# A change to a kernel

A Trainium2 kernel in raw Bass. Each change is traced through the code before it is run; then its result is given, and at the end why.

## The inputs

From the reference program:

~~~python
kernel_name = 'mk_vit_tower_d1_tok_img1024_r4_73d1cf'
~~~

The reference program's inputs, by name, type and shape:

~~~text
x: float32 [16, 3, 256, 256]
L0_tok_scharr: float32 [2, 1, 3, 3]
L0_attn_w_qkv: float32 [3072, 256]
L0_attn_w_out: float32 [256, 1024]
L0_ffn_sim_matrix: float32 [256, 16]
L0_ffn_gates: float32 [16]
L0_ffn_q_proj: float32 [16, 256, 128]
L0_ffn_k_proj: float32 [16, 256, 128]
L0_ffn_v_proj: float32 [16, 256, 128]
L0_ffn_o_proj: float32 [16, 128, 256]
~~~

## The kernel

This version passes the check below. Parts that the changes do not touch are left out, as marked.

~~~python
from contextlib import ExitStack
import numpy as np
import concourse.bass as bass
from concourse import mybir
F32 = mybir.dt.float32
F32R = mybir.dt.float32r
U32 = mybir.dt.uint32
ALU = mybir.AluOpType
ACT = mybir.ActivationFunctionType
AX_X = mybir.AxisListType.X
P = 128
IMAGES, CHANNELS, ROWS, COLS = 16, 3, 256, 256
TT = ROWS // P
CT = COLS // P
HEADS, HEAD_DIM, WINDOW = 16, 64, 64
HALF = HEAD_DIM // 2
PAIRS = HEADS // 2
GROUPS = HEADS // 4
BLOCKS = ROWS // WINDOW
KEYS = 2 * WINDOW
GROUP_COLS = 3 * 4 * HEAD_DIM
RAW_SLOTS = 5
MOVES = 8
GRAY = (0.2989, 0.587, 0.114)
LN_EPS, RMS_EPS = 1e-5, 1e-6
MASKED = -1e9
EXCLUDED = 1e29
EXPERTS, EXPERT_DIM = 16, 128
EXPERT_COLS = 3 * EXPERT_DIM
SCORE_SCALE = float(EXPERT_DIM) ** -0.5
def positive(eng, sem, count):
    if isinstance(count, int) and count <= 0:
        return
    eng.wait_ge(sem, count)
def shape_constants():
# ... lines 36 to 38 left out
    cos, sin = np.tile(cos, (4, 1)), np.tile(sin, (4, 1))
# ... lines 40 to 58 left out
    return {"rope": np.stack([rope_q, rope_k], 1).reshape(P, 2, 3, ROWS), "mask": mask, "row": row,
            "edge": edge, "identity": np.eye(P, dtype=np.float32),
            "numbers": np.tile(np.arange(EXPERTS, dtype=np.float32), (P, 1))}
# ... lines 62 to 68 left out
    (part, (step, two), inner) = ap.ap
    return bass.AP(tensor=ap.tensor, offset=ap.offset + step, ap=[list(part), [-step, two], list(inner)])
def build(nc, x, scharr, scharr_last, w_qkv, w_out, sim, gates, w_moe, w_moe_out, rope, mask, row, edge, identity, numbers, out,
          stop_after_a=False):
    with ExitStack() as ctx:
        def sem(name):
            return ctx.enter_context(nc.semaphore(name))
        def sb(name, shape, dt=F32, scope=ctx):
            return scope.enter_context(nc.sbuf_tensor(name, shape, dt))
        bank = [ctx.enter_context(nc.psum_tensor(f"bank{i}", [P, 512], F32)) for i in range(8)]
        h_all = sb("h_all", [P, IMAGES * TT, COLS])
        ident = sb("ident", [P, P])
        minus_half = sb("minus_half", [P, TT])
        carrier = sb("carrier", [P, 1])
# ... lines 83 to 169 left out
        stored = sem("stored")
        TAPS, CONSTS = 5, 3
        CHUNKS = CT * GROUPS + PAIRS // 2
# ... lines 173 to 185 left out
        def bodies(eng, body):
            body(0, True, True)
            with eng.Fori(1, IMAGES - 2) as n:
                body(n, True, True)
            body(IMAGES - 2, True, False)
            body(IMAGES - 1, False, False)
# ... lines 192 to 246 left out
            def body(n, project, edges, load):
                for g in range(GROUPS):
                    if edges and g == 0:
                        load_halo(n + 2)
                    if project:
                        move_rotated(n + 1, g)
                        move_values(n + 1, g)
# ... lines 254 to 293 left out
            def body(n, project, edges, load):
                for p in range(PAIRS):
                    if project:
                        rotate(n + 1, p // 2, p % 2)
                    if project or p < PAIRS - 1:
                        normalise(n, p + 1)
                    if edges and p == 2:
                        add_edges(n + 2)
                    if edges and p == 4:
                        inverse_root(n + 2)
# ... lines 304 to 322 left out
            def split_x(f):
                act.wait_ge(xt_done, f + 1)
                positive(act, v_done, GROUPS * f)
                nc.scalar.activation(x_hi[:, :, :], misc_bank[:, :].rearrange("p (t c) -> p t c", t=CT),
                                     ACT.Copy).then_inc(x_hi_done, 1)
# ... lines 328 to 424 left out
            def layer_norm(f):
                dve.wait_ge(rstd_done, f + 1)
                positive(dve, xt_done, f)
                for t in range(TT):
                    last = nc.vector.tensor_scalar(xn[:, t:t + 1, :], h_all[:, bass.ds(f * TT + t, 1), :],
                                                   moments[:, t, 0:1], rstd[:, t:t + 1],
                                                   ALU.subtract, ALU.mult)
                last.then_inc(xn_done, 1)
            def split_x(f):
                dve.wait_ge(x_hi_done, f + 1)
                nc.vector.tensor_tensor(x_lo[:, :, :], misc_bank[:, :].rearrange("p (t c) -> p t c", t=CT),
                                        x_hi[:, :, :].bitcast(F32), ALU.subtract).then_inc(x_lo_done, 1)
# ... lines 437 to 564 left out
            def transpose_x(f):
                pe.wait_ge(xn_done, f + 1)
                for ct in range(CT):
                    for t in range(TT):
                        last = nc.tensor.transpose(misc_bank[:, ct * ROWS + t * P:ct * ROWS + (t + 1) * P],
                                                   xn[:, t, ct * P:(ct + 1) * P], ident[:, :])
                last.then_inc(xt_done, 1)
# ... lines 572 to 700 left out
        b_ = lambda name, shape, dt=F32: sb(name, shape, dt)
# ... lines 702 to 705 left out
        raw = b_("raw", [P, 2, 4 * COLS])
# ... lines 707 to 711 left out
        m_stats = b_("m_stats", [P, TT, 6])
        m_moments = b_("m_moments", [P, TT, 2])
        m_spread = b_("m_spread", [P, TT])
        m_rstd = b_("m_rstd", [P, TT])
        m_square = b_("m_square", [P, TT])
        m_rnorm = b_("m_rnorm", [P, TT])
        m_xn = b_("m_xn", [P, TT, COLS])
        m_x = b_("m_x", [P, CT, ROWS])
        mx_hi = b_("mx_hi", [P, CT, ROWS], F32R)
        mx_lo = b_("mx_lo", [P, CT, ROWS], F32R)
# ... lines 722 to 730 left out
        share = b_("share", [P, 3, TT, EXPERTS])
        share_n = b_("share_n", [P, TT, EXPERTS])
        part = b_("part", [P, TT, EXPERT_COLS])
        qkv = b_("qkv", [P, TT, EXPERT_COLS])
        qkt = b_("qkt", [P, 2, ROWS])
        m_bias = b_("m_bias", [P, 2, TT])
        m_prob = b_("m_prob", [P, TT, ROWS])
        m_total = b_("m_total", [P, TT])
        m_inv = b_("m_inv", [P, TT])
        m_prob_t = b_("m_prob_t", [P, TT, ROWS])
        mo_t_hi = b_("mo_t_hi", [P, ROWS], F32R)
        mo_t_lo = b_("mo_t_lo", [P, ROWS], F32R)
        out_part = b_("out_part", [P, TT, COLS])
        result = b_("result", [P, TT, COLS])
        chunk_bank = bank[0:4]
        down_bank = bank[4:6]
        turn_bank, attn_bank = bank[6], bank[7]
        logit_ps = turn_bank[:, 0:TT * EXPERTS].rearrange("p (t e) -> p t e", t=TT)
        STEPS = EXPERTS * TT
        DOWNS = EXPERTS // 2 * TT
        M_CHUNKS = EXPERTS + EXPERTS // 4
        m_const_loaded = sem("m_const_loaded")
        m_raw_loaded = [sem(f"m_raw_loaded{i}") for i in range(2)]
        ones_set = sem("ones_set")
        m_hi_ready = sem("m_hi_ready")
        m_lo_ready = sem("m_lo_ready")
# ... lines 757 to 763 left out
        norm_step = sem("norm_step")
        m_spread_done = sem("m_spread_done")
        m_rstd_done = sem("m_rstd_done")
        m_square_done = sem("m_square_done")
        m_rnorm_done = sem("m_rnorm_done")
        m_xn_done = sem("m_xn_done")
        m_xt_done = sem("m_xt_done")
        m_x_done = sem("m_x_done")
        mx_hi_done = sem("mx_hi_done")
        mx_lo_done = sem("mx_lo_done")
# ... lines 774 to 779 left out
        shifted = sem("shifted")
        step_done = sem("step_done")
# ... lines 782 to 794 left out
        mo_lo_done = sem("mo_lo_done")
        down_done = sem("down_done")
        down_step = sem("down_step")
        def m_chunk(n):
            slot = raw[:, n % 2, :]
            if n < EXPERTS:
                view = slot[:, 0:CT * EXPERT_COLS].rearrange("p (a c) -> p a c", a=CT)
                return w_moe[:, n, :, :], view, me_hi[:, n, :, :], me_lo[:, n, :, :]
            e = 4 * (n - EXPERTS)
            return (w_moe_out[:, e:e + 4, :], slot.rearrange("p (a c) -> p a c", a=4),
                    mo_hi[:, e:e + 4, :], mo_lo[:, e:e + 4, :])
        @block.sync
        def _(sp):
            sp.wait_ge(resid_done, IMAGES)
            sp.dma_start(sim_t[:, :, :], sim.rearrange("(a p) e -> p a e", p=P)).then_inc(m_const_loaded, 16)
            sp.dma_start(gate_t[:, :], gates.partition_broadcast(P)).then_inc(m_const_loaded, 16)
            sp.dma_start(expert_no[:, :], numbers).then_inc(m_const_loaded, 16)
            for n in range(M_CHUNKS):
                if n >= 2:
                    sp.wait_ge(m_hi_ready, n - 1)
                    sp.wait_ge(m_lo_ready, n - 1)
                src, slot, _, _ = m_chunk(n)
                sp.dma_start(slot, src).then_inc(m_raw_loaded[n % 2], 16)
        @block.gpsimd
        def _(pool):
            pool.wait_ge(resid_done, IMAGES)
            nc.gpsimd.memset(ones[:, :], 1.0).then_inc(ones_set, 1)
            def roots(f):
                pool.wait_ge(m_spread_done, f + 1)
# ... lines 824 to 831 left out
            def body(b, project, front):
                if front:
                    roots(b + 2)
                pool.wait_ge(down_step, 2 * DOWNS * (b + 1))
                pool.dma_start(out[b].rearrange("(t p) c -> p t c", p=P), result[:, :, :]).then_inc(stored, 16)
            bodies(pool, body)
            pool.wait_ge(stored, 16 * IMAGES)
        @block.scalar
        def _(act):
            def evacuate_x(f):
                act.wait_ge(m_xt_done, f + 1)
                positive(act, logits_done, f)
                positive(act, mx_lo_done, f)
                nc.scalar.activation(m_x[:, :, :], turn_bank[:, :].rearrange("p (a c) -> p a c", a=CT),
                                     ACT.Copy).then_inc(m_x_done, 1)
            def split_x(f):
                positive(act, step_done, STEPS * f)
                act.wait_ge(m_x_done, f + 1)
                nc.scalar.activation(mx_hi[:, :, :], m_x[:, :, :], ACT.Copy).then_inc(mx_hi_done, 1)
            def router_exponent(f):
                act.wait_ge(router_in, f + 1)
                nc.scalar.activation(active[:, :, :], gated[:, :, :], ACT.Exp).then_inc(router_exp, 1)
            act.wait_ge(resid_done, IMAGES)
            act.wait_ge(m_const_loaded, 48)
            nc.scalar.activation(gate_t[:, :], gate_t[:, :], ACT.Exp, scale=-1.0).then_inc(gate_exp, 1)
            for n in range(M_CHUNKS):
                act.wait_ge(m_raw_loaded[n % 2], 16 * (n // 2 + 1))
                _, slot, hi, _ = m_chunk(n)
                nc.scalar.activation(hi, slot, ACT.Copy).then_inc(m_hi_ready, 1)
                if n == 2:
                    evacuate_x(0)
                    split_x(0)
                if n == 4:
                    router_exponent(0)
            evacuate_x(1)
            router_exponent(1)
            split_x(1)
            def body(b, project, front):
                act.wait_ge(qk_turned, b + 1)
                positive(act, m_scores, b)
                nc.scalar.activation(qkt[:, :, :], turn_bank[:, :].rearrange("p (a c) -> p a c", a=2),
                                     ACT.Copy).then_inc(qkt_done, 1)
                act.wait_ge(m_bias_done, b + 1)
                positive(act, m_turned, b)
                for t in range(TT):
                    last = nc.scalar.activation(m_prob[:, t, :], attn_bank[:, t * ROWS:(t + 1) * ROWS], ACT.Exp,
                                                bias=m_bias[:, 1, t:t + 1], scale=SCORE_SCALE,
                                                accum_out=m_total[:, t:t + 1])
                last.then_inc(m_exp, 1)
                act.wait_ge(m_turned, b + 1)
                nc.scalar.activation(m_prob_t[:, :, :], attn_bank[:, :].rearrange("p (a c) -> p a c", a=TT),
                                     ACT.Copy).then_inc(m_prob_t_done, 1)
                act.wait_ge(mixed, b + 1)
                positive(act, down_done, DOWNS * b)
                nc.scalar.activation(mo_t_hi[:, :], attn_bank[:, 0:ROWS], ACT.Copy).then_inc(mo_hi_done, 1)
                if front:
                    evacuate_x(b + 2)
                    router_exponent(b + 2)
                    split_x(b + 2)
            bodies(act, body)
        @block.vector
        def _(dve):
            def statistics(f):
                for t in range(TT):
                    last = nc.vector.bn_stats(m_stats[:, t, :], h_all[:, bass.ds(f * TT + t, 1), :])
                last.then_inc(norm_step, 1)
                dve.wait_ge(norm_step, 4 * f + 1)
                positive(dve, m_rnorm_done, f)
                nc.vector.memset(carrier[:, :], 0.0)
                for t in range(TT):
                    last = nc.vector.bn_aggr(m_moments[:, t, :], m_stats[:, t, :])
                last.then_inc(norm_step, 1)
                dve.wait_ge(norm_step, 4 * f + 2)
                nc.vector.tensor_scalar(m_spread[:, :], m_moments[:, :, 1], LN_EPS, None, ALU.add)\
                    .then_inc(m_spread_done, 1)
            def layer_norm(f):
                dve.wait_ge(m_rstd_done, f + 1)
                nc.vector.tensor_tensor(m_square[:, :], m_rstd[:, :], m_rstd[:, :], ALU.mult).then_inc(norm_step, 1)
                positive(dve, m_xt_done, f)
                for t in range(TT):
                    last = nc.vector.tensor_scalar(m_xn[:, t:t + 1, :], h_all[:, bass.ds(f * TT + t, 1), :],
                                                   m_moments[:, t, 0:1], m_rstd[:, t:t + 1],
                                                   ALU.subtract, ALU.mult)
                last.then_inc(m_xn_done, 1)
                dve.wait_ge(norm_step, 4 * f + 3)
                nc.vector.tensor_tensor(m_square[:, :], m_square[:, :], m_moments[:, :, 1], ALU.mult)\
                    .then_inc(norm_step, 1)
                dve.wait_ge(norm_step, 4 * f + 4)
                nc.vector.tensor_scalar(m_square[:, :], m_square[:, :], float(COLS), 1e-24, ALU.mult, ALU.max)\
                    .then_inc(m_square_done, 1)
            def split_x(f):
                dve.wait_ge(mx_hi_done, f + 1)
                nc.vector.tensor_tensor(mx_lo[:, :, :], m_x[:, :, :], mx_hi[:, :, :].bitcast(F32), ALU.subtract)\
                    .then_inc(mx_lo_done, 1)
            ROUTER_STEPS = 12
            def router(f, section):
                base = ROUTER_STEPS * f
                def after(step):
                    dve.wait_ge(router_step, base + step)
                if section == 0:
                    dve.wait_ge(logits_done, f + 1)
                    dve.wait_ge(m_rnorm_done, f + 1)
                    for t in range(TT):
                        last = nc.vector.scalar_tensor_tensor(
                            out=logit[:, t, :], in0=logit_ps[:, t, :], scalar=m_rnorm[:, t:t + 1],
                            in1=gate_t[:, :], op0=ALU.mult, op1=ALU.subtract)
                    last.then_inc(logits_read, 1)
                    dve.wait_ge(logits_read, f + 1)
                    nc.vector.tensor_scalar(active[:, :, :], logit[:, :, :], 0.0, None, ALU.is_gt)\
                        .then_inc(router_step, 1)
                    for t in range(TT):
                        last = nc.vector.max(top[:, t, :], logit[:, t, :])
                    last.then_inc(router_step, 1)
                    after(2)
                    nc.vector.tensor_reduce(row_stat[:, :], active[:, :, :], AX_X, ALU.max)\
                        .then_inc(router_step, 1)
                    for t in range(TT):
                        last = nc.vector.max_index(top_at[:, t, :], top[:, t, :], logit[:, t, :])
                    last.then_inc(router_step, 1)
                    after(4)
                    nc.vector.tensor_copy(top_no[:, :, :], top_at[:, :, 0:2]).then_inc(router_step, 1)
                    nc.vector.tensor_scalar(idle[:, :], row_stat[:, :], 0.0, None, ALU.is_equal)\
                        .then_inc(router_step, 1)
                    after(5)
                    for t in range(TT):
                        last = nc.vector.tensor_scalar(fallback[:, t, :], expert_no[:, :], top_no[:, t, 0:1], None,
                                                       ALU.is_equal)
                    last.then_inc(router_step, 1)
                    after(7)
                    for t in range(TT):
                        last = nc.vector.scalar_tensor_tensor(
                            out=fallback[:, t, :], in0=expert_no[:, :], scalar=top_no[:, t, 1:2],
                            in1=fallback[:, t, :], op0=ALU.is_equal, op1=ALU.max)
                    last.then_inc(router_step, 1)
                    nc.vector.tensor_scalar(gated[:, :, :], logit[:, :, :], 0.0, None, ALU.max)
                    after(8)
                    for t in range(TT):
                        last = nc.vector.scalar_tensor_tensor(
                            out=active[:, t, :], in0=fallback[:, t, :], scalar=idle[:, t:t + 1],
                            in1=active[:, t, :], op0=ALU.mult, op1=ALU.max)
                    last.then_inc(router_step, 1)
                    after(9)
                    nc.vector.tensor_scalar(fallback[:, :, :], active[:, :, :], 1.0, EXCLUDED, ALU.subtract,
                                            ALU.mult).then_inc(router_step, 1)
                    after(10)
                    nc.vector.tensor_tensor(gated[:, :, :], gated[:, :, :], fallback[:, :, :], ALU.add)\
                        .then_inc(router_step, 1)
                    after(11)
                    nc.vector.tensor_reduce(row_stat[:, :], gated[:, :, :], AX_X, ALU.max)\
                        .then_inc(router_step, 1)
                    after(12)
                    nc.vector.tensor_tensor(gated[:, :, :], gated[:, :, :],
                                            row_stat[:, :].unsqueeze(2).to_broadcast([P, TT, EXPERTS]),
                                            ALU.subtract).then_inc(router_in, 1)
                else:
                    dve.wait_ge(router_exp, f + 1)
                    nc.vector.tensor_reduce(row_stat[:, :], active[:, :, :], AX_X, ALU.add).then_inc(share_step, 1)
                    dve.wait_ge(share_step, 3 * f + 1)
                    nc.vector.reciprocal(idle[:, :], row_stat[:, :]).then_inc(share_step, 1)
                    dve.wait_ge(share_step, 3 * f + 2)
                    nc.vector.tensor_tensor(share[:, 2, :, :], active[:, :, :],
                                            idle[:, :].unsqueeze(2).to_broadcast([P, TT, EXPERTS]),
                                            ALU.mult).then_inc(share_step, 1)
            def shift_shares(f):
                dve.wait_ge(share_step, 3 * f + 3)
                positive(dve, combined, STEPS * f)
                if not (isinstance(f, int) and f == 0):
                    nc.vector.tensor_copy(share[:, 0, :, :], share[:, 1, :, :]).then_inc(shifted, 1)
                    dve.wait_ge(shifted, 2 * f)
                    nc.vector.tensor_copy(share[:, 1, :, :], share[:, 2, :, :]).then_inc(shifted, 1)
                else:
                    nc.vector.tensor_copy(share[:, 1, :, :], share[:, 2, :, :]).then_inc(shifted, 1)
                dve.wait_ge(shifted, 2 * f + 1)
            def combine(m, k):
                e, t = k // TT, k % TT
                done = STEPS * m + k
                dve.wait_ge(step_done, done + 1)
                src = chunk_bank[k % 4][:, 0:EXPERT_COLS]
                by = share[:, 1, t, e:e + 1]
                if e == 0:
                    nc.vector.tensor_scalar(part[:, t, :], src, by, None, ALU.mult).then_inc(combined, 1)
                    return
                dve.wait_ge(combined, done - 1)
                if e == EXPERTS - 1:
                    positive(dve, mixed, m)
                nc.vector.scalar_tensor_tensor(out=(qkv if e == EXPERTS - 1 else part)[:, t, :], in0=src, scalar=by,
                                               in1=part[:, t, :], op0=ALU.mult, op1=ALU.add).then_inc(combined, 1)
# ... lines 1019 to 1036 left out
            def add_down(b, j):
                t = j % TT
                dve.wait_ge(down_done, DOWNS * b + j + 1)
                if j == 0:
                    dve.wait_ge(share_n_done, b + 1)
                for i in range(2):
                    e = 2 * (j // TT) + i
                    at = 2 * DOWNS * b + 2 * j + i
                    if e == 0:
                        before = h_all[:, bass.ds(b * TT + t, 1), :]
                    else:
                        before = out_part[:, t:t + 1, :]
                        dve.wait_ge(down_step, at if i else at - 2)
                    last_e = e == EXPERTS - 1
                    if last_e and t == 0:
                        positive(dve, stored, 16 * b)
                    ins = nc.vector.scalar_tensor_tensor(
                        out=(result if last_e else out_part)[:, t:t + 1, :],
                        in0=down_bank[j % 2][:, i * COLS:(i + 1) * COLS].unsqueeze(1),
                        scalar=share_n[:, t, e:e + 1], in1=before, op0=ALU.mult, op1=ALU.add)
                    ins.then_inc(down_step, 1)
            statistics(0)
            layer_norm(0)
            dve.wait_ge(gate_exp, 1)
            nc.vector.tensor_scalar(gate_t[:, :], gate_t[:, :], 1.0, None, ALU.add).then_inc(setup_step, 1)
            dve.wait_ge(setup_step, 1)
            nc.vector.reciprocal(gate_t[:, :], gate_t[:, :]).then_inc(setup_step, 1)
            nc.vector.tensor_tensor(sim_sq[:, :, :], sim_t[:, :, :], sim_t[:, :, :], ALU.mult).then_inc(sim_squared, 1)
            dve.wait_ge(sim_summed_ps, 1)
            nc.vector.tensor_scalar(sim_sq[:, 1, :], attn_bank[:, 0:EXPERTS], 1e-24, None, ALU.max)\
                .then_inc(sim_summed, 1)
            dve.wait_ge(sim_root, 1)
            nc.vector.tensor_tensor(sim_t[:, :, :], sim_t[:, :, :],
                                    sim_sq[:, 0:1, :].to_broadcast([P, CT, EXPERTS]), ALU.mult).then_inc(sim_ready, 1)
            dve.wait_ge(setup_step, 2)
            for n in range(EXPERTS):
                dve.wait_ge(m_hi_ready, n + 1)
                _, slot, hi, lo = m_chunk(n)
                nc.vector.tensor_tensor(lo, slot, hi.bitcast(F32), ALU.subtract).then_inc(m_lo_ready, 1)
                if n == 2:
                    split_x(0)
                    router(0, 0)
                if n == 4:
                    router(0, 1)
                    shift_shares(0)
                if n >= 5:
                    for k in range(TT * (n - 5), TT * (n - 4)):
                        combine(0, k)
            for k in range(TT * (EXPERTS - 5), STEPS):
                combine(0, k)
            for n in range(EXPERTS, M_CHUNKS):
                dve.wait_ge(m_hi_ready, n + 1)
                _, slot, hi, lo = m_chunk(n)
                nc.vector.tensor_tensor(lo, slot, hi.bitcast(F32), ALU.subtract).then_inc(m_lo_ready, 1)
            statistics(1)
            layer_norm(1)
            router(1, 0)
            router(1, 1)
            shift_shares(1)
            split_x(1)
            def body(b, project, front):
                for k in range(STEPS):
                    if project:
                        combine(b + 1, k)
                    if k == 3:
                        attention_max(b)
                    if k == 6:
                        normalise_shares(b)
                    if k == 11:
                        split_mixed(b)
                    if front and k == 8:
                        statistics(b + 2)
                    if front and k == 12:
                        layer_norm(b + 2)
                    if front and k == 21:
                        router(b + 2, 0)
                    if front and k == 26:
                        router(b + 2, 1)
                    if 13 <= k < 27:
                        add_down(b, k - 13)
                if front:
                    shift_shares(b + 2)
                    split_x(b + 2)
                elif project:
                    nc.vector.tensor_copy(share[:, 0, :, :], share[:, 1, :, :]).then_inc(shifted, 1)
                    dve.wait_ge(shifted, 2 * (b + 2))
                for j in range(DOWNS - 2, DOWNS):
                    add_down(b, j)
            bodies(dve, body)
        @block.tensor
        def _(pe):
            def transpose_x(f):
                pe.wait_ge(m_xn_done, f + 1)
                positive(pe, qkt_done, f - 1)
                for ct in range(CT):
                    for t in range(TT):
                        last = nc.tensor.transpose(turn_bank[:, ct * ROWS + t * P:ct * ROWS + (t + 1) * P],
                                                   m_xn[:, t, ct * P:(ct + 1) * P], ident[:, :])
                last.then_inc(m_xt_done, 1)
            def logits(f):
                pe.wait_ge(m_x_done, f + 1)
                if isinstance(f, int) and f == 0:
                    pe.wait_ge(sim_ready, 1)
                for t in range(TT):
                    for ct in range(CT):
                        last = nc.tensor.matmul(logit_ps[:, t, :], m_x[:, ct, t * P:(t + 1) * P], sim_t[:, ct, :],
                                                start=(ct == 0), stop=(ct == CT - 1))
                last.then_inc(logits_done, 1)
            def expert_step(m, k):
                e, t = k // TT, k % TT
                if k == 0:
                    pe.wait_ge(mx_lo_done, m + 1)
                positive(pe, combined, STEPS * m + k - 3)
                if isinstance(m, int) and m == 0 and t == 0:
                    pe.wait_ge(m_lo_ready, e + 1)
                dst = chunk_bank[k % 4][:, 0:EXPERT_COLS]
                n = 0
# ... lines 1154 to 1205 left out
            logits(0)
            for k in range(STEPS):
                expert_step(0, k)
            transpose_x(1)
            logits(1)
            def body(b, project, front):
                for k in range(STEPS):
                    if project:
# ... lines 1214 to 1219 left out
                        transpose_prob(b)
                    if k == 10:
                        mix_values(b)
                    if front and k == 14:
                        transpose_x(b + 2)
                    if front and k == 19:
                        logits(b + 2)
                    if 12 <= k < 26:
                        down_step_pair(b, k - 12)
# ... lines 1229 to 1248 left out
def kernel(x, L0_tok_scharr, L0_attn_w_qkv, L0_attn_w_out, L0_ffn_sim_matrix, L0_ffn_gates, L0_ffn_q_proj,
# ... lines 1250 to 1256 left out
    args = {name: nc.dram_tensor(f"in_{name}", a.shape, mybir.dt.from_np(a.dtype), kind="ExternalInput").ap()
            for name, a in arrays.items()}
    out = nc.dram_tensor("out", (IMAGES, ROWS, COLS), F32, kind="ExternalOutput").ap()
# ... lines 1260 to 1264 left out
~~~

## The check

Each version is built for the chip and then run in the instruction-level simulator with its race detector on. The run must end, and the outputs must be finite and agree with the reference within bounds. A version can fail by a data race, a semaphore race, a deadlock, NaN or inf, wrong values, a read of memory that it has not written, or a refusal by the build. The simulator fills memory that was never written with NaN and refuses most reads of bytes that still belong to an earlier tile.

## Change 1, to the kernel above

~~~diff
--- before.py
+++ after.py
@@ -732,16 +732,14 @@
         share_n = b_("share_n", [P, TT, EXPERTS])
         part = b_("part", [P, TT, EXPERT_COLS])
         qkv = b_("qkv", [P, TT, EXPERT_COLS])
-        qkt = b_("qkt", [P, 2, ROWS])
         m_bias = b_("m_bias", [P, 2, TT])
-        m_prob = b_("m_prob", [P, TT, ROWS])
         m_total = b_("m_total", [P, TT])
         m_inv = b_("m_inv", [P, TT])
-        m_prob_t = b_("m_prob_t", [P, TT, ROWS])
         mo_t_hi = b_("mo_t_hi", [P, ROWS], F32R)
         mo_t_lo = b_("mo_t_lo", [P, ROWS], F32R)
-        out_part = b_("out_part", [P, TT, COLS])
-        result = b_("result", [P, TT, COLS])
+        out_part = b_("out_part", [P, 2, TT, COLS])
+        work = b_("work", [P, 5, TT * ROWS])
+        qkt, m_prob, m_prob_t, result = (work[:, i, :].rearrange("p (t c) -> p t c", t=TT) for i in range(4))
         chunk_bank = bank[0:4]
         down_bank = bank[4:6]
         turn_bank, attn_bank = bank[6], bank[7]
@@ -749,8 +747,9 @@
         STEPS = EXPERTS * TT
         DOWNS = EXPERTS // 2 * TT
         M_CHUNKS = EXPERTS + EXPERTS // 4
+        M_SLOTS = 5
         m_const_loaded = sem("m_const_loaded")
-        m_raw_loaded = [sem(f"m_raw_loaded{i}") for i in range(2)]
+        m_raw_loaded = [sem(f"m_raw_loaded{i}") for i in range(M_SLOTS)]
         ones_set = sem("ones_set")
         m_hi_ready = sem("m_hi_ready")
         m_lo_ready = sem("m_lo_ready")
@@ -795,8 +794,17 @@
         mo_lo_done = sem("mo_lo_done")
         down_done = sem("down_done")
         down_step = sem("down_step")
+        summed = sem("summed")
+        work_space = work[:, :, :].rearrange("p a b -> p (a b)")
+        m_slots = [raw[:, i, :] for i in range(2)] + [work_space[:, i * CT * EXPERT_COLS:(i + 1) * CT * EXPERT_COLS]
+                                                      for i in range(3)]
+        m_slot_of = [n % M_SLOTS for n in range(EXPERTS)] + [(n + 1) % 2 for n in range(M_CHUNKS - EXPERTS)]
+        def m_loads(n):
+            return sum(1 for k in range(n + 1) if m_slot_of[k] == m_slot_of[n])
+        def m_split_before(n):
+            return max([k + 1 for k in range(n) if m_slot_of[k] == m_slot_of[n]], default=0)
         def m_chunk(n):
-            slot = raw[:, n % 2, :]
+            slot = m_slots[m_slot_of[n]]
             if n < EXPERTS:
                 view = slot[:, 0:CT * EXPERT_COLS].rearrange("p (a c) -> p a c", a=CT)
                 return w_moe[:, n, :, :], view, me_hi[:, n, :, :], me_lo[:, n, :, :]
@@ -810,11 +818,10 @@
             sp.dma_start(gate_t[:, :], gates.partition_broadcast(P)).then_inc(m_const_loaded, 16)
             sp.dma_start(expert_no[:, :], numbers).then_inc(m_const_loaded, 16)
             for n in range(M_CHUNKS):
-                if n >= 2:
-                    sp.wait_ge(m_hi_ready, n - 1)
-                    sp.wait_ge(m_lo_ready, n - 1)
+                positive(sp, m_hi_ready, m_split_before(n))
+                positive(sp, m_lo_ready, m_split_before(n))
                 src, slot, _, _ = m_chunk(n)
-                sp.dma_start(slot, src).then_inc(m_raw_loaded[n % 2], 16)
+                sp.dma_start(slot, src).then_inc(m_raw_loaded[m_slot_of[n]], 16)
         @block.gpsimd
         def _(pool):
             pool.wait_ge(resid_done, IMAGES)
@@ -832,7 +839,11 @@
             def body(b, project, front):
                 if front:
                     roots(b + 2)
+                positive(pool, stored, 16 * b)
                 pool.wait_ge(down_step, 2 * DOWNS * (b + 1))
+                nc.gpsimd.tensor_tensor(result[:, :, :], out_part[:, 0, :, :], out_part[:, 1, :, :],
+                                        ALU.add).then_inc(summed, 1)
+                pool.wait_ge(summed, b + 1)
                 pool.dma_start(out[b].rearrange("(t p) c -> p t c", p=P), result[:, :, :]).then_inc(stored, 16)
             bodies(pool, body)
             pool.wait_ge(stored, 16 * IMAGES)
@@ -841,31 +852,42 @@
             def evacuate_x(f):
                 act.wait_ge(m_xt_done, f + 1)
                 positive(act, logits_done, f)
-                positive(act, mx_lo_done, f)
+                positive(act, mx_lo_done, TT * f)
                 nc.scalar.activation(m_x[:, :, :], turn_bank[:, :].rearrange("p (a c) -> p a c", a=CT),
                                      ACT.Copy).then_inc(m_x_done, 1)
-            def split_x(f):
-                positive(act, step_done, STEPS * f)
-                act.wait_ge(m_x_done, f + 1)
-                nc.scalar.activation(mx_hi[:, :, :], m_x[:, :, :], ACT.Copy).then_inc(mx_hi_done, 1)
+            def split_x(f, t):
+                positive(act, step_done, STEPS * f - TT + 1 + t)
+                if t == 0:
+                    act.wait_ge(m_x_done, f + 1)
+                nc.scalar.activation(mx_hi[:, :, t * P:(t + 1) * P], m_x[:, :, t * P:(t + 1) * P],
+                                     ACT.Copy).then_inc(mx_hi_done, 1)
             def router_exponent(f):
                 act.wait_ge(router_in, f + 1)
                 nc.scalar.activation(active[:, :, :], gated[:, :, :], ACT.Exp).then_inc(router_exp, 1)
+            def high_part(n):
+                act.wait_ge(m_raw_loaded[m_slot_of[n]], 16 * m_loads(n))
+                _, slot, hi, _ = m_chunk(n)
+                nc.scalar.activation(hi, slot, ACT.Copy).then_inc(m_hi_ready, 1)
             act.wait_ge(resid_done, IMAGES)
             act.wait_ge(m_const_loaded, 48)
             nc.scalar.activation(gate_t[:, :], gate_t[:, :], ACT.Exp, scale=-1.0).then_inc(gate_exp, 1)
-            for n in range(M_CHUNKS):
-                act.wait_ge(m_raw_loaded[n % 2], 16 * (n // 2 + 1))
-                _, slot, hi, _ = m_chunk(n)
-                nc.scalar.activation(hi, slot, ACT.Copy).then_inc(m_hi_ready, 1)
+            for n in range(EXPERTS):
+                high_part(n)
                 if n == 2:
                     evacuate_x(0)
-                    split_x(0)
+                    split_x(0, 0)
+                    split_x(0, 1)
                 if n == 4:
                     router_exponent(0)
-            evacuate_x(1)
-            router_exponent(1)
-            split_x(1)
+                if n == 10:
+                    evacuate_x(1)
+                if n == 12:
+                    router_exponent(1)
+            split_x(1, 0)
+            split_x(1, 1)
+            for n in range(EXPERTS, M_CHUNKS):
+                high_part(n)
+            act.wait_ge(m_lo_ready, EXPERTS)
             def body(b, project, front):
                 act.wait_ge(qk_turned, b + 1)
                 positive(act, m_scores, b)
@@ -878,6 +900,8 @@
                                                 bias=m_bias[:, 1, t:t + 1], scale=SCORE_SCALE,
                                                 accum_out=m_total[:, t:t + 1])
                 last.then_inc(m_exp, 1)
+                if front:
+                    evacuate_x(b + 2)
                 act.wait_ge(m_turned, b + 1)
                 nc.scalar.activation(m_prob_t[:, :, :], attn_bank[:, :].rearrange("p (a c) -> p a c", a=TT),
                                      ACT.Copy).then_inc(m_prob_t_done, 1)
@@ -885,50 +909,57 @@
                 positive(act, down_done, DOWNS * b)
                 nc.scalar.activation(mo_t_hi[:, :], attn_bank[:, 0:ROWS], ACT.Copy).then_inc(mo_hi_done, 1)
                 if front:
-                    evacuate_x(b + 2)
                     router_exponent(b + 2)
-                    split_x(b + 2)
+                    split_x(b + 2, 0)
+                    split_x(b + 2, 1)
             bodies(act, body)
         @block.vector
         def _(dve):
-            def statistics(f):
-                for t in range(TT):
-                    last = nc.vector.bn_stats(m_stats[:, t, :], h_all[:, bass.ds(f * TT + t, 1), :])
-                last.then_inc(norm_step, 1)
-                dve.wait_ge(norm_step, 4 * f + 1)
-                positive(dve, m_rnorm_done, f)
-                nc.vector.memset(carrier[:, :], 0.0)
-                for t in range(TT):
-                    last = nc.vector.bn_aggr(m_moments[:, t, :], m_stats[:, t, :])
-                last.then_inc(norm_step, 1)
-                dve.wait_ge(norm_step, 4 * f + 2)
-                nc.vector.tensor_scalar(m_spread[:, :], m_moments[:, :, 1], LN_EPS, None, ALU.add)\
-                    .then_inc(m_spread_done, 1)
-            def layer_norm(f):
-                dve.wait_ge(m_rstd_done, f + 1)
-                nc.vector.tensor_tensor(m_square[:, :], m_rstd[:, :], m_rstd[:, :], ALU.mult).then_inc(norm_step, 1)
-                positive(dve, m_xt_done, f)
-                for t in range(TT):
-                    last = nc.vector.tensor_scalar(m_xn[:, t:t + 1, :], h_all[:, bass.ds(f * TT + t, 1), :],
-                                                   m_moments[:, t, 0:1], m_rstd[:, t:t + 1],
-                                                   ALU.subtract, ALU.mult)
-                last.then_inc(m_xn_done, 1)
-                dve.wait_ge(norm_step, 4 * f + 3)
-                nc.vector.tensor_tensor(m_square[:, :], m_square[:, :], m_moments[:, :, 1], ALU.mult)\
-                    .then_inc(norm_step, 1)
-                dve.wait_ge(norm_step, 4 * f + 4)
-                nc.vector.tensor_scalar(m_square[:, :], m_square[:, :], float(COLS), 1e-24, ALU.mult, ALU.max)\
-                    .then_inc(m_square_done, 1)
-            def split_x(f):
-                dve.wait_ge(mx_hi_done, f + 1)
-                nc.vector.tensor_tensor(mx_lo[:, :, :], m_x[:, :, :], mx_hi[:, :, :].bitcast(F32), ALU.subtract)\
+            def statistics(f, step):
+                if step == 0:
+                    for t in range(TT):
+                        last = nc.vector.bn_stats(m_stats[:, t, :], h_all[:, bass.ds(f * TT + t, 1), :])
+                    last.then_inc(norm_step, 1)
+                if step == 1:
+                    dve.wait_ge(norm_step, 4 * f + 1)
+                    positive(dve, m_rnorm_done, f)
+                    nc.vector.memset(carrier[:, :], 0.0)
+                    for t in range(TT):
+                        last = nc.vector.bn_aggr(m_moments[:, t, :], m_stats[:, t, :])
+                    last.then_inc(norm_step, 1)
+                if step == 2:
+                    dve.wait_ge(norm_step, 4 * f + 2)
+                    nc.vector.tensor_scalar(m_spread[:, :], m_moments[:, :, 1], LN_EPS, None, ALU.add)\
+                        .then_inc(m_spread_done, 1)
+            def layer_norm(f, step):
+                if step == 0:
+                    dve.wait_ge(m_rstd_done, f + 1)
+                    nc.vector.tensor_tensor(m_square[:, :], m_rstd[:, :], m_rstd[:, :], ALU.mult).then_inc(norm_step, 1)
+                    positive(dve, m_xt_done, f)
+                    for t in range(TT):
+                        last = nc.vector.tensor_scalar(m_xn[:, t:t + 1, :], h_all[:, bass.ds(f * TT + t, 1), :],
+                                                       m_moments[:, t, 0:1], m_rstd[:, t:t + 1],
+                                                       ALU.subtract, ALU.mult)
+                    last.then_inc(m_xn_done, 1)
+                if step == 1:
+                    dve.wait_ge(norm_step, 4 * f + 3)
+                    nc.vector.tensor_tensor(m_square[:, :], m_square[:, :], m_moments[:, :, 1], ALU.mult)\
+                        .then_inc(norm_step, 1)
+                if step == 2:
+                    dve.wait_ge(norm_step, 4 * f + 4)
+                    nc.vector.tensor_scalar(m_square[:, :], m_square[:, :], float(COLS), 1e-24, ALU.mult, ALU.max)\
+                        .then_inc(m_square_done, 1)
+            def split_x(f, t):
+                dve.wait_ge(mx_hi_done, TT * f + t + 1)
+                nc.vector.tensor_tensor(mx_lo[:, :, t * P:(t + 1) * P], m_x[:, :, t * P:(t + 1) * P],
+                                        mx_hi[:, :, t * P:(t + 1) * P].bitcast(F32), ALU.subtract)\
                     .then_inc(mx_lo_done, 1)
-            ROUTER_STEPS = 12
-            def router(f, section):
+            ROUTER_STEPS, ROUTER_PIECES = 12, 14
+            def router(f, piece):
                 base = ROUTER_STEPS * f
                 def after(step):
                     dve.wait_ge(router_step, base + step)
-                if section == 0:
+                if piece == 0:
                     dve.wait_ge(logits_done, f + 1)
                     dve.wait_ge(m_rnorm_done, f + 1)
                     for t in range(TT):
@@ -936,27 +967,32 @@
                             out=logit[:, t, :], in0=logit_ps[:, t, :], scalar=m_rnorm[:, t:t + 1],
                             in1=gate_t[:, :], op0=ALU.mult, op1=ALU.subtract)
                     last.then_inc(logits_read, 1)
+                if piece == 1:
                     dve.wait_ge(logits_read, f + 1)
                     nc.vector.tensor_scalar(active[:, :, :], logit[:, :, :], 0.0, None, ALU.is_gt)\
                         .then_inc(router_step, 1)
                     for t in range(TT):
                         last = nc.vector.max(top[:, t, :], logit[:, t, :])
                     last.then_inc(router_step, 1)
+                if piece == 2:
                     after(2)
                     nc.vector.tensor_reduce(row_stat[:, :], active[:, :, :], AX_X, ALU.max)\
                         .then_inc(router_step, 1)
                     for t in range(TT):
                         last = nc.vector.max_index(top_at[:, t, :], top[:, t, :], logit[:, t, :])
                     last.then_inc(router_step, 1)
+                if piece == 3:
                     after(4)
                     nc.vector.tensor_copy(top_no[:, :, :], top_at[:, :, 0:2]).then_inc(router_step, 1)
                     nc.vector.tensor_scalar(idle[:, :], row_stat[:, :], 0.0, None, ALU.is_equal)\
                         .then_inc(router_step, 1)
+                if piece == 4:
                     after(5)
                     for t in range(TT):
                         last = nc.vector.tensor_scalar(fallback[:, t, :], expert_no[:, :], top_no[:, t, 0:1], None,
                                                        ALU.is_equal)
                     last.then_inc(router_step, 1)
+                if piece == 5:
                     after(7)
                     for t in range(TT):
                         last = nc.vector.scalar_tensor_tensor(
@@ -964,30 +1000,37 @@
                             in1=fallback[:, t, :], op0=ALU.is_equal, op1=ALU.max)
                     last.then_inc(router_step, 1)
                     nc.vector.tensor_scalar(gated[:, :, :], logit[:, :, :], 0.0, None, ALU.max)
+                if piece == 6:
                     after(8)
                     for t in range(TT):
                         last = nc.vector.scalar_tensor_tensor(
                             out=active[:, t, :], in0=fallback[:, t, :], scalar=idle[:, t:t + 1],
                             in1=active[:, t, :], op0=ALU.mult, op1=ALU.max)
                     last.then_inc(router_step, 1)
+                if piece == 7:
                     after(9)
                     nc.vector.tensor_scalar(fallback[:, :, :], active[:, :, :], 1.0, EXCLUDED, ALU.subtract,
                                             ALU.mult).then_inc(router_step, 1)
+                if piece == 8:
                     after(10)
                     nc.vector.tensor_tensor(gated[:, :, :], gated[:, :, :], fallback[:, :, :], ALU.add)\
                         .then_inc(router_step, 1)
+                if piece == 9:
                     after(11)
                     nc.vector.tensor_reduce(row_stat[:, :], gated[:, :, :], AX_X, ALU.max)\
                         .then_inc(router_step, 1)
+                if piece == 10:
                     after(12)
                     nc.vector.tensor_tensor(gated[:, :, :], gated[:, :, :],
                                             row_stat[:, :].unsqueeze(2).to_broadcast([P, TT, EXPERTS]),
                                             ALU.subtract).then_inc(router_in, 1)
-                else:
+                if piece == 11:
                     dve.wait_ge(router_exp, f + 1)
                     nc.vector.tensor_reduce(row_stat[:, :], active[:, :, :], AX_X, ALU.add).then_inc(share_step, 1)
+                if piece == 12:
                     dve.wait_ge(share_step, 3 * f + 1)
                     nc.vector.reciprocal(idle[:, :], row_stat[:, :]).then_inc(share_step, 1)
+                if piece == 13:
                     dve.wait_ge(share_step, 3 * f + 2)
                     nc.vector.tensor_tensor(share[:, 2, :, :], active[:, :, :],
                                             idle[:, :].unsqueeze(2).to_broadcast([P, TT, EXPERTS]),
@@ -998,9 +1041,7 @@
                 if not (isinstance(f, int) and f == 0):
                     nc.vector.tensor_copy(share[:, 0, :, :], share[:, 1, :, :]).then_inc(shifted, 1)
                     dve.wait_ge(shifted, 2 * f)
-                    nc.vector.tensor_copy(share[:, 1, :, :], share[:, 2, :, :]).then_inc(shifted, 1)
-                else:
-                    nc.vector.tensor_copy(share[:, 1, :, :], share[:, 2, :, :]).then_inc(shifted, 1)
+                nc.vector.tensor_copy(share[:, 1, :, :], share[:, 2, :, :]).then_inc(shifted, 1)
                 dve.wait_ge(shifted, 2 * f + 1)
             def combine(m, k):
                 e, t = k // TT, k % TT
@@ -1039,24 +1080,30 @@
                 dve.wait_ge(down_done, DOWNS * b + j + 1)
                 if j == 0:
                     dve.wait_ge(share_n_done, b + 1)
+                if j < TT:
+                    positive(dve, summed, b)
+                else:
+                    dve.wait_ge(down_step, 2 * DOWNS * b + 2 * (j - TT + 1))
                 for i in range(2):
                     e = 2 * (j // TT) + i
-                    at = 2 * DOWNS * b + 2 * j + i
-                    if e == 0:
-                        before = h_all[:, bass.ds(b * TT + t, 1), :]
+                    src = down_bank[j % 2][:, i * COLS:(i + 1) * COLS].unsqueeze(1)
+                    if e == 1:
+                        ins = nc.vector.tensor_scalar(out_part[:, 1, t:t + 1, :], src, share_n[:, t, e:e + 1], None,
+                                                      ALU.mult)
                     else:
-                        before = out_part[:, t:t + 1, :]
-                        dve.wait_ge(down_step, at if i else at - 2)
-                    last_e = e == EXPERTS - 1
-                    if last_e and t == 0:
-                        positive(dve, stored, 16 * b)
-                    ins = nc.vector.scalar_tensor_tensor(
-                        out=(result if last_e else out_part)[:, t:t + 1, :],
-                        in0=down_bank[j % 2][:, i * COLS:(i + 1) * COLS].unsqueeze(1),
-                        scalar=share_n[:, t, e:e + 1], in1=before, op0=ALU.mult, op1=ALU.add)
+                        before = h_all[:, bass.ds(b * TT + t, 1), :] if e == 0 else out_part[:, i, t:t + 1, :]
+                        ins = nc.vector.scalar_tensor_tensor(out=out_part[:, i, t:t + 1, :], in0=src,
+                                                             scalar=share_n[:, t, e:e + 1], in1=before,
+                                                             op0=ALU.mult, op1=ALU.add)
                     ins.then_inc(down_step, 1)
-            statistics(0)
-            layer_norm(0)
+            def low_part(n):
+                dve.wait_ge(m_hi_ready, n + 1)
+                _, slot, hi, lo = m_chunk(n)
+                nc.vector.tensor_tensor(lo, slot, hi.bitcast(F32), ALU.subtract).then_inc(m_lo_ready, 1)
+            for step in range(3):
+                statistics(0, step)
+            for step in range(3):
+                layer_norm(0, step)
             dve.wait_ge(gate_exp, 1)
             nc.vector.tensor_scalar(gate_t[:, :], gate_t[:, :], 1.0, None, ALU.add).then_inc(setup_step, 1)
             dve.wait_ge(setup_step, 1)
@@ -1070,53 +1117,61 @@
                                     sim_sq[:, 0:1, :].to_broadcast([P, CT, EXPERTS]), ALU.mult).then_inc(sim_ready, 1)
             dve.wait_ge(setup_step, 2)
             for n in range(EXPERTS):
-                dve.wait_ge(m_hi_ready, n + 1)
-                _, slot, hi, lo = m_chunk(n)
-                nc.vector.tensor_tensor(lo, slot, hi.bitcast(F32), ALU.subtract).then_inc(m_lo_ready, 1)
+                low_part(n)
                 if n == 2:
-                    split_x(0)
-                    router(0, 0)
+                    split_x(0, 0)
+                    split_x(0, 1)
+                    for piece in range(11):
+                        router(0, piece)
                 if n == 4:
-                    router(0, 1)
+                    for piece in range(11, ROUTER_PIECES):
+                        router(0, piece)
                     shift_shares(0)
                 if n >= 5:
                     for k in range(TT * (n - 5), TT * (n - 4)):
                         combine(0, k)
+                if 5 <= n < 8:
+                    statistics(1, n - 5)
+                if 8 <= n < 11:
+                    layer_norm(1, n - 8)
             for k in range(TT * (EXPERTS - 5), STEPS):
                 combine(0, k)
-            for n in range(EXPERTS, M_CHUNKS):
-                dve.wait_ge(m_hi_ready, n + 1)
-                _, slot, hi, lo = m_chunk(n)
-                nc.vector.tensor_tensor(lo, slot, hi.bitcast(F32), ALU.subtract).then_inc(m_lo_ready, 1)
-            statistics(1)
-            layer_norm(1)
-            router(1, 0)
-            router(1, 1)
+                piece = k - TT * (EXPERTS - 5)
+                if piece <= 9:
+                    router(1, piece)
+            for piece in range(10, ROUTER_PIECES):
+                router(1, piece)
             shift_shares(1)
-            split_x(1)
+            split_x(1, 0)
+            split_x(1, 1)
             def body(b, project, front):
                 for k in range(STEPS):
+                    if front and k == STEPS - 1:
+                        split_x(b + 2, 0)
                     if project:
                         combine(b + 1, k)
-                    if k == 3:
+                    if isinstance(b, int) and b == 0 and k < M_CHUNKS - EXPERTS:
+                        low_part(EXPERTS + k)
+                    if k == 4:
                         attention_max(b)
-                    if k == 6:
+                    if k == 7:
                         normalise_shares(b)
                     if k == 11:
                         split_mixed(b)
-                    if front and k == 8:
-                        statistics(b + 2)
-                    if front and k == 12:
-                        layer_norm(b + 2)
-                    if front and k == 21:
-                        router(b + 2, 0)
-                    if front and k == 26:
-                        router(b + 2, 1)
+                    if front:
+                        if k < 3:
+                            statistics(b + 2, k)
+                        if k in (5, 6, 8):
+                            layer_norm(b + 2, (5, 6, 8).index(k))
+                        if 13 <= k < 24:
+                            router(b + 2, k - 13)
+                        if 26 <= k < 29:
+                            router(b + 2, k - 15)
                     if 13 <= k < 27:
                         add_down(b, k - 13)
                 if front:
                     shift_shares(b + 2)
-                    split_x(b + 2)
+                    split_x(b + 2, 1)
                 elif project:
                     nc.vector.tensor_copy(share[:, 0, :, :], share[:, 1, :, :]).then_inc(shifted, 1)
                     dve.wait_ge(shifted, 2 * (b + 2))
@@ -1144,8 +1199,8 @@
                 last.then_inc(logits_done, 1)
             def expert_step(m, k):
                 e, t = k // TT, k % TT
-                if k == 0:
-                    pe.wait_ge(mx_lo_done, m + 1)
+                if k < TT:
+                    pe.wait_ge(mx_lo_done, TT * m + k + 1)
                 positive(pe, combined, STEPS * m + k - 3)
                 if isinstance(m, int) and m == 0 and t == 0:
                     pe.wait_ge(m_lo_ready, e + 1)
@@ -1206,8 +1261,10 @@
             logits(0)
             for k in range(STEPS):
                 expert_step(0, k)
-            transpose_x(1)
-            logits(1)
+                if k == 14:
+                    transpose_x(1)
+                if k == 20:
+                    logits(1)
             def body(b, project, front):
                 for k in range(STEPS):
                     if project:
@@ -1220,9 +1277,9 @@
                         transpose_prob(b)
                     if k == 10:
                         mix_values(b)
-                    if front and k == 14:
+                    if front and k == 6:
                         transpose_x(b + 2)
-                    if front and k == 19:
+                    if front and k == 9:
                         logits(b + 2)
                     if 12 <= k < 26:
                         down_step_pair(b, k - 12)
~~~

### Trace

1. Hunks in order.
- Buffers: `qkt`, `m_prob`, `m_prob_t` and `result` become views of `work`; `out_part` gains an axis of 2.
- Raw slots: five instead of two, with `m_slot_of`, `m_loads`, `m_split_before` and five `m_raw_loaded` semaphores; `summed` is new.
- SP: loads wait on the last split of the same slot.
- Pool: adds `out_part[:, 0]` and `out_part[:, 1]` into `result`, increments `summed`, then stores.
- Scalar prologue: `split_x` goes by token half; `evacuate_x(1)` moves to n == 10 and `router_exponent(1)` to n == 12 of the chunk loop; chunks 16 to 19 follow.
- Scalar body: `evacuate_x(b + 2)` moves up after `m_exp`.
- Vector functions: `statistics`, `layer_norm` and `router` are cut into pieces; `add_down` has two chains.
- Vector prologue: statistics(1) and layer_norm(1) enter the chunk loop; `router(1, piece)` follows that loop; low parts 16 to 19 go into body 0.
- Tensor: `expert_step` waits per half; `transpose_x(1)` goes to k == 14, `logits(1)` to k == 20; in the body they go to k == 6 and 9.

2. Space and shapes. Removed are five buffers of 512 fp32, 5 × 2048 = 10240 bytes per partition. Added are `out_part` with 4096 and `work` with 5 × 512 × 4 = 10240, so growth is 4096 bytes. The total cannot be formed, since many allocations are left out. The three work slots take 3 × 768 = 2304 elements of 2560, in bounds. The closing chunks need 4 × 256 = 1024 columns; `(n + 1) % 2` gives slots 1, 0, 1, 0, all in `raw`, whose rows are 1024 wide. They fit.

3. Do slot loads overwrite data still being split? For n = 5, slot 0 last held chunk 0, so `m_split_before(5)` = 1 and SP waits for `m_hi_ready` ≥ 1 and `m_lo_ready` ≥ 1. For n = 16, slot 1 last held chunk 11 (11 % 5 = 1), so the wait is 12. For n = 18, slot 1 last held chunk 16, wait 17. Each load follows both readers. `m_loads(5)` = 2, so the act waits for 32 on `m_raw_loaded[0]`; the second increment cannot mix with the first because DMA 5 was issued after chunk 0 was split, hence after 16 had arrived. `positive(sp, m_lo_ready, ...)` closes this.

4. Is the new Pool add legal and ordered? Both inputs and the output are SBUF fp32; no PSUM is touched. It waits for `down_step` ≥ 32 × (b + 1), and `positive(pool, stored, 16 * b)` protects `result`. The DMA follows `pool.wait_ge(summed, b + 1)`. On the Vector side the next image's first writes wait on `positive(dve, summed, b)`. Overwriting `out_part` is ordered.

5. Prologue of ScalarE, traced up to n = 10. `high_part(n)` waits on a load, then raises `m_hi_ready` to n + 1. At n == 2 come `evacuate_x(0)` and both halves of `split_x(0, t)`; `STEPS * f - TT + 1 + t` gives -1 and 0, so no wait. At n == 4 `router_exponent(0)` needs `router_in` ≥ 1. VectorE reaches `router(0, 10)` inside its own n == 2 branch, needing only `m_hi_ready` ≥ 3, which is given. So this passes.

6. Does `evacuate_x(1)` at n == 10 close a cycle? It needs `m_xt_done` ≥ 2, from PE after `expert_step(0, 14)`. That step needs `combined` ≥ 14 - 3 = 11 and `m_lo_ready` ≥ 8. VectorE in iteration n = 10 runs `low_part(10)` (wait `m_hi_ready` ≥ 11) and then combines 10 and 11, which need steps 10 and 11 done. ScalarE has already executed `high_part(10)`, so `m_hi_ready` is 11. `combined` reaches 11 after k = 10 and PE goes on. `transpose_x(1)` needs `m_xn_done` ≥ 2 from `layer_norm(1, 0)`, which stands at n = 8. It overwrites `turn_bank` with logits(0), which the router read before combine(0, 0), and step 14 sits behind `combined` ≥ 11. No cycle here, and the bank is ordered.

7. Next is `if n == 12: router_exponent(1)` on ScalarE. Its wait is `act.wait_ge(router_in, f + 1)`, that is 2. The producer is `.then_inc(router_in, 1)` in piece 10. `router(0, 10)` gave the first increment. Where does `router(1, 10)` stand? It is in `for piece in range(10, ROUTER_PIECES): router(1, piece)`, after the loop over k from 22 to 31, itself after the whole `for n in range(EXPERTS)` loop on VectorE.

8. Can VectorE reach that point while ScalarE is at n == 12? ScalarE has then run `high_part(0)` to `high_part(12)`, so `m_hi_ready` = 13. VectorE runs `low_part(12)` with wait 13, and combines 14 and 15. At n = 13, `low_part(13)` has `dve.wait_ge(m_hi_ready, n + 1)`, that is 14. Only `high_part(13)` makes it 14, and it comes after `router_exponent(1)` in ScalarE's program order. ScalarE waits for `router_in` = 2, VectorE for `m_hi_ready` = 14. Neither is served.

9. Could another increment break it? `m_hi_ready` is incremented only in `high_part`; `router_in` only in router piece 10. In the second phase the left-out Vector helpers, such as `attention_max`, are none that VectorE calls before `low_part(13)`, and `router` itself is printed whole. The Trainium skill's overview says each engine has its own instruction stream and synchronises only through semaphores. A wait in ScalarE's stream therefore holds the later `high_part(13)`; no reordering lifts it.

10. Does PE stop too? `expert_step(0, 26)` has e = 13, t = 0 and waits `m_lo_ready` ≥ 14; and before that `combined` stops at 16, so step 20 (needs 17) is not issued. `logits(1)` at k == 20 is thus not even reached, so `router(1, 0)` could not run either. SP and Pool wait behind these.

11. Remaining places, briefly. `transpose_x(b + 2)` at k == 6 waits `qkt_done` ≥ b + 1, so the turned q and k are copied out first; `evacuate_x` waits `mx_lo_done` ≥ 2f before rewriting `m_x`. The split halves wait for `step_done` = 32f - 1 and 32f, the last users of each token half. The first `add_down` writes of both chains wait on `summed`; later ones wait for `down_step` of the pair two before. None of these shows an earlier failure, and the loop body is never entered.

12. Weighing. The cycle between ScalarE at `router_exponent(1)` and VectorE at `low_part(13)` is certain on every schedule and comes in the prologue of the second phase. No race or unwritten read was found ahead of it; space rests on unseen allocations with growth of only 4 KiB. The forecast is that the run never ends.

Verdict before the run: it deadlocks (chance of passing: 2 in 100).

### Result

The version deadlocked.

~~~text
DeadlockException: Deadlock detected!
simulate(): machine quiescent with 13 timeline(s) still parked — deadlock:
  Core 0: DVE waits for ACT, ACT waits for DVE.
  The program has branches, so an instruction said to be still to come may never run.
  Core 0: DVE is stuck at I-4773 (TensorTensor, kernel.py:1102): m_hi_ready (Sem163) is 13 and must be >= 14. ACT I-4501 (Activation, kernel.py:870) would add 1, but comes 1 instruction after I-4499, where ACT is stuck; 6 more instructions would add to it.
  Core 0: ACT is stuck at I-4499 (Activation, kernel.py:866): router_in (Sem186) is 1 and must be >= 2. DVE I-4858 (TensorTensor, kernel.py:1024) would add 1, but comes 56 instructions after I-4
~~~

## Trying a fix

Steps 7 and 8 of the trace found this: ACT at line 866 is `router_exponent(1)`, with `router_in` 1 of 2; DVE at line 1102 is `low_part(13)`, with `m_hi_ready` 13 of 14. The exponent must follow the whole chunk loop.

~~~diff
--- before.py
+++ after.py
@@ -882,6 +882,5 @@
                 if n == 10:
                     evacuate_x(1)
-                if n == 12:
-                    router_exponent(1)
+            router_exponent(1)
             split_x(1, 0)
             split_x(1, 1)
~~~

All sixteen `high_part` calls now precede the wait, so VectorE can finish its low parts and combines and reach `router(1, 10)`. Piece 11 then gets `router_exp`, and the split halves follow. No count or space changes. The first fault stopped the run before the loop body, so the risk is there: the reordered `evacuate_x(b + 2)`, the closing chunks against the left-out PE waits, and races in `work`. Printed waits appear to cover them. Chance of passing: 85 in 100.

The patched version passed the check.

The pass confirms that the hang is gone; the patched version was not run on a chip. The patch cures the fault and adds no wait. It gives up only the place inside the chunk loop, where `router_exponent(1)` could not finish; `evacuate_x(1)` keeps its new place at n == 10. By the printed waits `router_exponent(1)` could also stand after `split_x(1, 0)` and `split_x(1, 1)`, which do not need it; that order was not run. No hunk was tested alone, so none is proven alone.

## Why change 1 failed

The deciding rule is from the code: each stream runs in program order, so a wait also holds every increment placed behind it. Before the change `router_exponent(1)` stood after ScalarE's whole chunk loop, so every high part was out first. The Trainium skill's page on debugging hangs counts unsatisfiable semaphore waits among the causes, so a chip would be expected to stop as well (not run).

The trace in hindsight. The forecast was right, and by the real cause: steps 7 and 8 decided it, and their counts hold. Step 9 rests partly on left-out lines not adding to these semaphores; the message bears it out for `m_hi_ready`, since seven increments remain, as many as chunks 13 to 19.

One false step: step 5 says `router(0, 10)` was reached "needing only `m_hi_ready` ≥ 3". VectorE there also waits on `mx_hi_done`, `logits_done` and `m_rnorm_done`, among others. The conclusion stands, because the run got past it.

In steps 2 and 10 the growth of 4096 bytes, `combined` stopping at 16 and step 20 needing 17 hold on a recount. The patched version leaves the slots, the Pool add and the rest of the change in place, so its pass agrees with the closings in steps 3, 4 and 11; that settles nothing about the chip.

To carry over. When a wait is moved earlier in one engine's stream, find where its producer stands in the other engine's stream, and check that no wait before that producer depends, directly or through another engine, on an increment placed behind the moved wait.
